# A change to a kernel

A Trainium2 kernel in Tile for eight cores. Each change is traced through the code before it is run; then its result is given, and at the end why.

## The inputs

From the reference program:

~~~python
kernel_name = 'mk_adj_preln_d4_adj_128_38d3dd'
~~~

The reference program's inputs, by name, type and shape, before any split over the cores:

~~~text
x: bfloat16 [64, 256, 128]
adj: bfloat16 [256, 256]
L0_gnn_b_lin: bfloat16 [256]
L0_gnn_a: bfloat16 [256]
L1_gnn_Wi: bfloat16 [128, 128]
L1_gnn_bi: bfloat16 [128]
L1_gnn_We: bfloat16 [256, 1]
L1_gnn_be: bfloat16 [1]
L1_gnn_Wn: bfloat16 [256, 128]
L1_gnn_bn: bfloat16 [128]
L1_gnn_Wm: bfloat16 [256, 128]
L1_gnn_bm: bfloat16 [128]
L2_gnn_q: bfloat16 [128, 128]
L2_gnn_k: bfloat16 [128, 128]
L2_gnn_v: bfloat16 [128, 128]
L3_gnn_w3_w: bfloat16 [128, 256]
L3_gnn_w3_b: bfloat16 [128]
L3_gnn_u3_w: bfloat16 [128, 128]
L3_gnn_u3_b: bfloat16 [128]
L3_gnn_w4_w: bfloat16 [128, 256]
L3_gnn_w4_b: bfloat16 [128]
L3_gnn_w5_w: bfloat16 [128, 256]
L3_gnn_w5_b: bfloat16 [128]
L3_gnn_u5_w: bfloat16 [128, 128]
L3_gnn_u5_b: bfloat16 [128]
~~~

## The kernel

This version passes the check below. Lines that stand in the diff are not repeated here, as marked.

~~~python
import concourse.bass as bass
from concourse import mybir
ALU = mybir.AluOpType
AF = mybir.ActivationFunctionType
AX = mybir.AxisListType
BF = mybir.dt.bfloat16
F32 = mybir.dt.float32
NB = 8
FALLBACK_OVER = 128
N_ACT = 11
N_POOL = [0] * 8
def input_shard_spec():
# ... lines 13 to 41 stand in the diff
    k.Wm = mat("L1_gnn_Wm", 2)
    k.bi = row("L1_gnn_bi")
# ... lines 44 to 50 stand in the diff
    k.w3 = mat("L3_gnn_w3_w", 1)
    k.w4 = mat("L3_gnn_w4_w", 1)
# ... lines 53 to 59 stand in the diff
    ps = k.gps([128, n, 128], BF)
    for i, s in enumerate(src_aps):
        nc.tensor.transpose(ps[:, i, :], s, k.ident[:])
    t = k.const.tile([128, n, 128], BF, name=name)
    nc.vector.tensor_copy(t[:], ps[:])
    return t
def prep0(k):
    nc, sb = k.nc, k.const
    k.ident = sb.tile([128, 128], BF, name="ident")
    nc.gpsimd.memset(k.ident[:], 1.0)
# ... lines 70 to 76 stand in the diff
    a = k.adj
    t = transp(k, [a[:, 0, 0:128], a[:, 1, 0:128], a[:, 0, 128:256], a[:, 1, 128:256]], "adjT")
    k.adjT = t[:].rearrange("p (t s) n -> p t (s n)", t=2)
    k.Wp = sb.tile([128, 2, 256], BF, name="Wp")
    nc.vector.tensor_scalar(k.Wp[:], k.adjT, 0.0, None, op0=ALU.max)
    k.Wn = sb.tile([128, 2, 256], BF, name="Wn_")
    nc.vector.tensor_scalar(k.Wn[:], k.adjT, 0.0, -1.0, op0=ALU.min, op1=ALU.mult)
    k.D = sb.tile([128, 128], BF, name="D")
    nc.vector.tensor_copy(k.D[:], k.ident[:])
    nc.vector.tensor_tensor(k.D[:, 1:128], k.ident[:, 1:128], k.ident[:, 0:127], op=ALU.subtract)
    k.tri = sb.tile([128, 128], BF, name="tri")
    nc.gpsimd.memset(k.tri[:], 1.0)
    nc.gpsimd.affine_select(out=k.tri[:], in_=k.tri[:], compare_op=ALU.is_gt, fill=0.0, base=0, pattern=[[1, 128]], channel_multiplier=-1)
    k.iota = sb.tile([128, 256], F32, name="iota")
    nc.gpsimd.iota(k.iota[:], pattern=[[1, 256]], base=0, channel_multiplier=0, allow_small_or_imprecise_dtypes=True)
    k.eidx = sb.tile([128, 2], F32, name="eidx")
    nc.gpsimd.iota(k.eidx[:], pattern=[[128, 2]], base=0, channel_multiplier=1, allow_small_or_imprecise_dtypes=True)
    k.Z = sb.tile([128, 2, 63], BF, name="Z")
    nc.vector.memset(k.Z[:], 0.0)
    k.ab = sb.tile([128, 2, 2], BF, name="ab")
    nc.vector.tensor_copy(k.ab[:, :, 0], k.a[:])
# ... lines 98 to 104 stand in the diff
    mt = sb.tile([128, 2, 256], F32, name="mt")
    nc.vector.tensor_scalar(mt[:], k.adjT, 0.0, 0.0025, op0=ALU.is_equal, op1=ALU.mult)
    nc.vector.scalar_tensor_tensor(k.maskT[:], k.adjT, 0.5, mt[:], op0=ALU.mult, op1=ALU.add)
    k.We1 = sb.tile([128, 256], BF, name="We1")
    nc.vector.tensor_copy(k.We1[:], k.We[:, 0, 0:1].to_broadcast([128, 256]))
    k.We2 = sb.tile([128, 128], BF, name="We2")
    nc.vector.tensor_copy(k.We2[:], k.We[:, 1, 0:1].to_broadcast([128, 128]))
    k.beh = sb.tile([128, 1], F32, name="beh")
    nc.vector.tensor_scalar(k.beh[:], k.be[:], 0.5, None, op0=ALU.mult)
    qk = transp(k, [k.q[:, 0, :], k.k[:, 0, :]], "qkT")
    gp = k.gps([128, 128], F32)
    nc.tensor.matmul(gp[:], qk[:, 0, :], qk[:, 1, :], start=True, stop=True)
    k.G = sb.tile([128, 128], BF, name="G")
    nc.vector.tensor_copy(k.G[:], gp[:])
    k.WT = sb.tile([128, 3, 128], BF, name="WT")
    for i, w in enumerate((k.w3, k.w4, k.w5)):
        ps = k.gps([128, 128], F32)
        nc.tensor.matmul(ps[:], w[:, 0, 0:128], k.ident[:], start=True, stop=False)
        nc.tensor.matmul(ps[:], w[:, 0, 128:256], k.ident[:], start=False, stop=True)
        nc.vector.tensor_copy(k.WT[:, i, :], ps[:])
    ut = transp(k, [k.u3[:, 0, :], k.u5[:, 0, :]], "UT")
    k.U3T = ut[:, 0, :]
    k.U5h = sb.tile([128, 128], BF, name="U5h")
    nc.vector.tensor_scalar(k.U5h[:], ut[:, 1, :], 0.5, None, op0=ALU.mult)
    k.bz = sb.tile([128, 3], F32, name="bz")
    b = k.b3
    nc.vector.tensor_tensor(k.bz[:, 0:1], b[0][:], b[1][:], op=ALU.add)
# ... lines 132 to 163 stand in the diff
    k.h0T = sb.tile([128, 16 * 128], BF, name="h0T")
    st = sb.tile([128, 16, 6], F32, name="st0")
# ... lines 166 to 185 stand in the diff
    for i in range(2):
        nc.vector.tensor_tensor(g1[:, i, :], hT[:, 1024 * i : 1024 * i + 512], hT[:, 1024 * i + 512 : 1024 * i + 1024], op=ALU.max)
    nc.vector.tensor_tensor(g4[:], g1[:, 0, :], g1[:, 1, :], op=ALU.max)
    hm = sb.tile([128, 1], BF, name="hm")
    nc.vector.reduce_max(hm[:], g4[:], axis=AX.X)
    mx = sp.tile([128, 4], F32, name="mx4")
    for w in range(2):
        for c in range(2):
            ps = k.gps([128, 512], F32)
            nc.tensor.matmul(ps[:], k.Wp[:, w, c * 128 : c * 128 + 128], g4[:], start=True, stop=True)
            nc.vector.reduce_max(mx[:, 2 * w + c : 2 * w + c + 1], ps[:], axis=AX.X)
    dn = k.gps([128, 2, 2], F32)
    for c in range(2):
        s = slice(c * 128, c * 128 + 128)
        nc.tensor.matmul(dn[:, c, 0:1], k.Wn[:, 0, s], hm[:], start=True, stop=False)
        nc.tensor.matmul(dn[:, c, 0:1], k.Wn[:, 1, s], hm[:], start=False, stop=True)
        nc.tensor.matmul(dn[:, c, 1:2], k.Wn[:, 1, s], hm[:], start=True, stop=False)
        nc.tensor.matmul(dn[:, c, 1:2], k.Wp[:, 1, s], hm[:], start=False, stop=True)
    V = nc.vector
    f2 = lambda n: sb.tile([128, 2], F32, name=n)
    up, lo, a2, amb, pos, q2, s2 = (f2(n) for n in ("s_up", "s_lo", "s_a2", "s_amb", "s_pos", "s_q2", "s_s2"))
    V.scalar_tensor_tensor(lo[:], dn[:, :, 0], -1.01, k.blin[:], op0=ALU.mult, op1=ALU.add)
    V.tensor_scalar(a2[:], lo[:], 1e-3, None, op0=ALU.is_lt)
    V.tensor_scalar(amb[:], dn[:, :, 1], 0.0, None, op0=ALU.is_gt)
    V.tensor_tensor(a2[:], a2[:], amb[:], op=ALU.mult)
    V.tensor_scalar(s2[:], lo[:], 1e-3, None, op0=ALU.is_ge)
    V.tensor_tensor(up[:], mx[:, 0:2], mx[:, 2:4], op=ALU.add)
    V.scalar_tensor_tensor(up[:], up[:], 1.01, k.blin[:], op0=ALU.mult, op1=ALU.add)
    V.scalar_tensor_tensor(amb[:], up[:], -1e-3, a2[:], op0=ALU.is_gt, op1=ALU.mult)
    ambb = sb.tile([128, 2], BF, name="ambb")
    V.tensor_copy(ambb[:], amb[:])
    pk = k.gps([128, 4], F32)
    nc.tensor.matmul(pk[:, 0:1], k.tri[:], ambb[:, 0:1], start=True, stop=True)
    nc.tensor.matmul(pk[:, 1:2], k.tri[:], ambb[:, 1:2], start=True, stop=False)
    nc.tensor.matmul(pk[:, 1:2], k.ones[:, 0:128], ambb[:, 0:1], start=False, stop=True)
    nc.tensor.matmul(pk[:, 2:3], k.ones[:, 0:128], ambb[:, 0:1], start=True, stop=False)
    nc.tensor.matmul(pk[:, 2:3], k.ones[:, 0:128], ambb[:, 1:2], start=False, stop=True)
    pks = sb.tile([128, 3], F32, name="pks")
    V.tensor_copy(pks[:], pk[:, 0:3])
    k.Ki = sb.tile([1, 1], mybir.dt.int32, name="Ki")
    V.tensor_copy(k.Ki[:], pks[0:1, 2:3])
    V.scalar_tensor_tensor(q2[:], k.eidx[:], pks[:, 2:3], pks[:, 0:2], op0=ALU.add, op1=ALU.subtract)
    V.tensor_tensor(pos[:], pks[:, 0:2], q2[:], op=ALU.subtract)
    V.tensor_tensor(pos[:], pos[:], amb[:], op=ALU.mult)
    V.tensor_tensor(pos[:], pos[:], q2[:], op=ALU.add)
    P = sb.tile([128, 2, 256], BF, name="Pm")
    for c in range(2):
        V.tensor_scalar(P[:, c, :], k.iota[:], pos[:, c : c + 1], None, op0=ALU.is_equal)
    k.WA = sb.tile([128, 2, 256], BF, name="WA")
    wp = k.gps([128, 2, 256], F32)
    for w in range(2):
        for c in range(2):
            nc.tensor.matmul(wp[:, w, :], k.adj[:, c, w * 128 : w * 128 + 128], P[:, c, :], start=(c == 0), stop=(c == 1))
    V.tensor_copy(k.WA[:], wp[:])
    pc = k.gps([128, 2, 2], F32)
    for o in range(2):
        for c in range(2):
            nc.tensor.matmul(pc[:, o, :], P[:, c, o * 128 : o * 128 + 128], k.ab[:, c, :], start=(c == 0), stop=(c == 1))
    pr = k.gps([1, 256], F32)
    for c in range(2):
        nc.tensor.matmul(pr[:], k.blin[:, c : c + 1], P[:, c, :], start=(c == 0), stop=(c == 1))
    V.tensor_copy(k.Z[:, :, 31:32], pc[:, :, 0:1])
    k.nbA = f2("nbA")
    V.tensor_scalar(k.nbA[:], pc[:, :, 1], -1.0, None, op0=ALU.mult)
    k.brow = sb.tile([1, 256], BF, name="brow")
    nc.scalar.activation(k.brow[:], pr[:], AF.Copy)
    V.tensor_scalar(q2[:], pos[:], 127.5, None, op0=ALU.is_ge)
    V.tensor_tensor(q2[:], q2[:], s2[:], op=ALU.mult)
    V.tensor_scalar(a2[:, 0:1], pks[:, 2:3], 128.5, None, op0=ALU.is_lt)
    c2 = sb.tile([128, 2], BF, name="c2")
    V.scalar_tensor_tensor(c2[:], q2[:], a2[:, 0:1], k.a[:], op0=ALU.mult, op1=ALU.mult)
    gp = k.gps([128, 1], F32)
    for c in range(2):
        nc.tensor.matmul(gp[:], k.adj[:, c, 128:256], k.qa[:, c : c + 1], start=(c == 0), stop=False)
    for c in range(2):
        nc.tensor.matmul(gp[:], k.adj[:, c, 128:256], c2[:, c : c + 1], start=False, stop=(c == 1))
    k.gB = sb.tile([128, 2, 128], BF, name="gB")
    V.tensor_copy(k.gB[:, 0, :], gp[:].to_broadcast([128, 128]))
    V.tensor_tensor(k.gB[:, 1, :], gp[:].to_broadcast([128, 128]), k.gB[:, 0, :], op=ALU.subtract)
def lanes(k, b, o, tag):
    nc, wk = k.nc, k.work
    hT = k.h0T[:, 256 * b : 256 * b + 256]
    v = wk.tile([128, 256], BF, tag="v" + tag, name="v")
    nu = wk.tile([128, 256, 2], BF, tag="nu" + tag, name="nu")
    ps = k.gps([128, 2, 256], F32)
    for w in range(2):
        nc.tensor.matmul(ps[:, w, :], k.WA[:, w, o * 128 : o * 128 + 128], hT, start=True, stop=True)
    nc.vector.tensor_copy(v[:], ps[:, 1, :])
    nc.scalar.activation(
        nu[:].rearrange("p (r k) d -> p r k d", k=8),
        ps[:, 0, :].rearrange("p (k r) -> p r k", k=8).unsqueeze(3).to_broadcast([128, 32, 8, 2]),
        AF.Identity, bias=k.nbA[:, o : o + 1], scale=-1.0)
    return v, nu
def maxblock(eng, M, v, nu, r0, R):
    eng.tensor_tensor(
        M[:].rearrange("p i (j d) -> p i j d", d=2),
        v[:].rearrange("p (j d) -> p j d", d=2).unsqueeze(1).to_broadcast([128, R * 8, 128, 2]),
        nu[:, r0 * 8 : r0 * 8 + R * 8, :].unsqueeze(2).to_broadcast([128, R * 8, 128, 2]),
        op=ALU.max)
def contract(k, E, M, o, r0, R, first=False):
    Mv = M[:].rearrange("p (r t g) j -> p r g t j", t=2, g=4)
    for r in range(r0, r0 + R):
        for g in range(4):
            k.nc.tensor.matmul(
                E[32 * g : 32 * g + 32, :, :], k.Z[:, o, 31 - r : 63 - r], Mv[:, r - r0, g, :, :],
# ... lines 291 to 302 stand in the diff
                maxblock(nc.vector, M, v, nu, r0, 2)
                contract(k, E, M, 1, r0, 2, first=(r0 == 0))
            nc.vector.tensor_copy(k.LB[:, b, :], E[:].rearrange("p t j -> p (t j)"))
def l0_setup(k, b):
    nc, wk = k.nc, k.work
    s = K()
    s.v, s.nu = lanes(k, b, 0, "a")
    hT = k.h0T[:, 256 * b : 256 * b + 256]
    ps = k.gps([128, 2, 128], F32)
    for t in range(2):
        nc.tensor.matmul(ps[:, t, :], hT[:, t * 128 : t * 128 + 128], k.WA[:, 0, 0:128], start=True, stop=False)
        nc.tensor.matmul(ps[:, t, :], k.ones[0:1, 0:128], k.brow[:, 0:128], start=False, stop=True)
    s.uT = wk.tile([128, 2, 128], BF, tag="uT", name="uT")
    nc.vector.tensor_copy(s.uT[:], ps[:])
    return s
def l0_pairs(k, b, s):
    nc = k.nc
    hT2 = k.h0T[:, 256 * b : 256 * b + 256].unsqueeze(1).to_broadcast([128, 2, 256])
    E = k.eps.tile([128, 2, 256], F32, tag="E", name="E")
# ... lines 322 to 331 stand in the diff
            A = k.afp.tile([128, 4, 256], F32, tag=f"A{t}", name="A")
            for q in range(2):
                nc.tensor.matmul(A[:, 2 * q : 2 * q + 2, :], k.WA[:, 1, 0:128], hT2, start=True, stop=True)
            AFT.append(A)
    D4, I4 = (x[:].rearrange("p (k r) -> p k r", r=32) for x in (k.D, k.ident))
    ra = 32 - na
    rp = ra - npl
    jobs = [(i / max(na, 1), "A", ra + i, 1) for i in range(na)]
    jobs += [(i / max(npl, 1), "P", rp + i, 1) for i in range(npl)]
    nd = (rp + RD - 1) // RD
    jobs += [(i / nd, "D", i * RD, min(RD, rp - i * RD)) for i in range(nd)]
    for _, kind, r, R in sorted(jobs):
        if kind == "A":
            M = k.mpool.tile([128, 8, 256], BF, tag="MA", name="MA")
            for t in range(2):
# ... lines 347 to 354 stand in the diff
            maxblock(nc.vector if kind == "D" else nc.gpsimd, M, s.v, s.nu, r, R)
        contract(k, E, M, 0, r, R)
# ... lines 357 to 362 stand in the diff
    P = wk.tile([128, 2, 256], BF, tag="P", name="P")
    sm = sp.tile([128, 2], F32, tag="sm", name="sm")
    for t in range(2):
        nc.scalar.activation(P[:, t, :], E[:, t, :], AF.Exp, bias=mx[:, t : t + 1], scale=0.8, accum_out=sm[:, t : t + 1])
    nc.vector.reciprocal(sm[:], sm[:])
    nc.vector.tensor_scalar(sm[:], sm[:], 0.5, None, op0=ALU.mult)
    pp = k.gps([128, 2, 256], BF)
    for tj in range(2):
        for ti in range(2):
            nc.tensor.transpose(pp[:, tj, ti * 128 : ti * 128 + 128], P[:, ti, tj * 128 : tj * 128 + 128], k.ident[:])
    PT = wk.tile([128, 2, 256], BF, tag="PT", name="PT")
    nc.vector.tensor_copy(PT[:], pp[:])
    O = k.gps([128, 2, 128], F32)
    for ti in range(2):
        for tj in range(2):
            nc.tensor.matmul(O[:, ti, :], PT[:, tj, ti * 128 : ti * 128 + 128], h[:, tj, :], start=(tj == 0), stop=(tj == 1))
# ... lines 379 to 478 stand in the diff
            for t in range(2):
                nc.tensor.matmul(mps[:, i, :], h[:, 2 * i + t, :], k.adjT[:, t, :], start=(t == 0), stop=(t == 1))
        mT = wk.tile([128, 512], BF, tag="mT", name="mT")
        nc.scalar.activation(mT[:], mps[:].rearrange("p i n -> p (i n)"), AF.Copy)
        tz = []
        for w in (1, 0):
            zp = k.gps([128, 512], F32)
            nc.tensor.matmul(zp[:], k.U3T, hT[:], start=True, stop=False)
            nc.tensor.matmul(zp[:], k.WT[:, w, :], mT[:], start=False, stop=True)
            t_ = wk.tile([128, 512], BF, tag=f"tz{w}", name=f"tz{w}")
            nc.scalar.activation(t_[:], zp[:], AF.Tanh, bias=k.bz[:, w : w + 1], scale=0.5)
            tz.append(t_)
        tr, tzz = tz
        q = wk.tile([128, 512], BF, tag="q", name="q")
        nc.vector.tensor_tensor(q[:], tr[:], hT[:], op=ALU.mult)
        hp = k.gps([128, 512], F32)
        nc.tensor.matmul(hp[:], k.WT[:, 2, :], mT[:], start=True, stop=False)
        nc.tensor.matmul(hp[:], k.U5h[:], hT[:], start=False, stop=False)
        nc.tensor.matmul(hp[:], k.U5h[:], q[:], start=False, stop=True)
        hv = wk.tile([128, 512], BF, tag="hv", name="hv")
        nc.scalar.activation(hv[:], hp[:], AF.Tanh, bias=k.bz[:, 2:3])
        nc.vector.tensor_scalar(tzz[:], tzz[:], 0.5, 0.5, op0=ALU.mult, op1=ALU.add)
        nc.vector.tensor_tensor(hv[:], hv[:], hT[:], op=ALU.subtract)
        nc.vector.tensor_tensor(hv[:], tzz[:], hv[:], op=ALU.mult)
        hT2 = k.st3.tile([128, 512], BF, tag="h3T", name="h3T")
        nc.vector.tensor_tensor(hT2[:], hT[:], hv[:], op=ALU.add)
        hT = hT2
        ps = k.gps([128, 4, 128], BF)
        for t in range(4):
            nc.tensor.transpose(ps[:, t, :], hT[:, t * 128 : t * 128 + 128], k.ident[:])
        if step < 4:
# ... lines 510 to 517 stand in the diff
    ev = k.outp.tile([128, 8, 512], BF, name=f"ev{p}")
    with tc.collective(replica_groups=[list(range(8))], shared_outs=[ev[:]], sems=1) as cc:
        (recv,) = cc.sems
        inc = cc.remote_dma_broadcast_einops(ev[:], y[:], remote_sem=recv, repeat="R p f -> S p R f")
        cc.wait_inc(recv, inc, acquire=[ev[:]])
    ov = out[:, :, :].rearrange("(r q i) (t p) d -> q p r (i t) d", r=8, q=4, i=2, p=128)
    for r in range(8):
        eng = nc.sync if r % 2 == 0 else nc.scalar
        eng.dma_start(out=ov[p][:, r, :, :], in_=ev[:, r, :].rearrange("p (a d) -> p a d", d=128))
def kernel(tc, ins, outs):
    k = K()
# ... lines 529 to 545 stand in the diff
                tc.psum_pool(name="afp", bufs=1, reuse_waits="tile") as k.afp,
                tc.psum_pool(name="gps1", bufs=2, reuse_waits="tile") as gp1,
            ):
                k.gps = lambda shape, dt: gp1.tile(shape, dt, tag="g", name="g")
                s = l0_setup(k, 0)
# ... lines 551 to 564 stand in the diff
~~~

## The check

Each version is built for the chip and then run in the instruction-level simulator with its race detector on. The run must end, and the outputs must be finite and agree with the reference within bounds. A version can fail by a data race, a semaphore race, a deadlock, NaN or inf, wrong values, a read of memory that it has not written, or a refusal by the build. The simulator fills memory that was never written with NaN and refuses most reads of bytes that still belong to an earlier tile. Tile gives a tile its slot at its first write; tiles of one tag take their slots in the order in which the code first writes them, while other ready work may be reordered; a deadlock over slots is found when the kernel is built.

## Change 1, to the kernel above

~~~diff
--- before.py
+++ after.py
@@ -13,29 +13,31 @@
     return {"x": (("core_a", "core_b", "hbm"), None, None)}
 class K:
     pass
-def load_weights(k, ins):
+def load_first(k, ins):
     nc, sb = k.nc, k.const
     k.adj = sb.tile([128, 2, 256], BF, name="adj")
-    nc.sync.dma_start(out=k.adj[:], in_=ins["adj"][:, :].rearrange("(t p) m -> p t m", p=128))
     k.xin = sb.tile([128, 16, 128], BF, name="xin")
     xr = ins["x"][:, :, :].rearrange("b (t p) d -> p (b t) d", p=128)
     for q in range(4):
         eng = nc.sync if q % 2 == 0 else nc.scalar
         eng.dma_start(out=k.xin[:, 4 * q : 4 * q + 4, :], in_=xr[:, 4 * q : 4 * q + 4, :])
-    def col(name, n):
-        t = sb.tile([128, n], BF, name="c_" + name)
-        nc.gpsimd.dma_start(out=t[:], in_=ins[name][:].rearrange("(c p) -> p c", p=128))
-        return t
+    nc.sync.dma_start(out=k.adj[:], in_=ins["adj"][:, :].rearrange("(t p) m -> p t m", p=128))
+    k.blin = col(k, ins, "L0_gnn_b_lin", 2)
+    k.a = col(k, ins, "L0_gnn_a", 2)
+def col(k, ins, name, n):
+    t = k.const.tile([128, n], BF, name="c_" + name)
+    k.nc.sync.dma_start(out=t[:], in_=ins[name][:].rearrange("(c p) -> p c", p=128))
+    return t
+def load_rest(k, ins):
+    nc, sb = k.nc, k.const
     def mat(name, chunks):
         t = sb.tile([128, chunks, ins[name].shape[1]], BF, name="m_" + name)
         nc.sync.dma_start(out=t[:], in_=ins[name][:, :].rearrange("(c p) m -> p c m", p=128))
         return t
     def row(name):
         t = sb.tile([1, 128], BF, name="r_" + name)
-        nc.gpsimd.dma_start(out=t[:], in_=ins[name][:].rearrange("(o m) -> o m", o=1))
+        nc.sync.dma_start(out=t[:], in_=ins[name][:].rearrange("(o m) -> o m", o=1))
         return t
-    k.blin = col("L0_gnn_b_lin", 2)
-    k.a = col("L0_gnn_a", 2)
     k.Wi = mat("L1_gnn_Wi", 1)
     k.We = mat("L1_gnn_We", 2)
     k.Wnn = mat("L1_gnn_Wn", 2)
@@ -44,7 +46,7 @@
     k.bn = row("L1_gnn_bn")
     k.bm = row("L1_gnn_bm")
     k.be = sb.tile([128, 1], BF, name="be")
-    nc.gpsimd.dma_start(out=k.be[:], in_=ins["L1_gnn_be"][:].rearrange("(o m) -> o m", o=1).to_broadcast([128, 1]))
+    nc.sync.dma_start(out=k.be[:], in_=ins["L1_gnn_be"][:].rearrange("(o m) -> o m", o=1).to_broadcast([128, 1]))
     k.q = mat("L2_gnn_q", 1)
     k.k = mat("L2_gnn_k", 1)
     k.v = mat("L2_gnn_v", 1)
@@ -53,7 +55,22 @@
     k.w5 = mat("L3_gnn_w5_w", 1)
     k.u3 = mat("L3_gnn_u3_w", 1)
     k.u5 = mat("L3_gnn_u5_w", 1)
-    k.b3 = [col("L3_gnn_" + n, 1) for n in ("w3_b", "u3_b", "w4_b", "w5_b", "u5_b")]
+    k.b3 = [col(k, ins, "L3_gnn_" + n, 1) for n in ("w3_b", "u3_b", "w4_b", "w5_b", "u5_b")]
+def rsqrt(k, y, v, n, tag):
+    V, sp = k.nc.vector, k.small
+    I32 = mybir.dt.int32
+    w = sp.tile([128, n], F32, tag=tag + "w", name="rw")
+    g = sp.tile([128, n], I32, tag=tag + "g", name="rg")
+    t = sp.tile([128, n], F32, tag=tag + "t", name="rt")
+    V.tensor_scalar(w[:], v, 1e-5, None, op0=ALU.add)
+    V.tensor_scalar(g[:], w[:].bitcast(I32), 1, None, op0=ALU.arith_shift_right)
+    V.tensor_scalar(g[:], g[:], -1.0, float(0x5F3759DF), op0=ALU.mult, op1=ALU.add)
+    z = g[:].bitcast(F32)
+    for it in range(3):
+        V.tensor_tensor(t[:], z, z, op=ALU.mult)
+        V.scalar_tensor_tensor(t[:], t[:], -0.5, w[:], op0=ALU.mult, op1=ALU.mult)
+        V.scalar_tensor_tensor(y, t[:], 1.5, z, op0=ALU.add, op1=ALU.mult)
+        z = y
 def transp(k, src_aps, name):
     nc = k.nc
     n = len(src_aps)
@@ -70,7 +87,7 @@
     nc.gpsimd.affine_select(out=k.ident[:], in_=k.ident[:], compare_op=ALU.is_equal, fill=0.0, base=0, pattern=[[-1, 128]], channel_multiplier=1)
     k.id125 = sb.tile([128, 128], BF, name="id125")
     nc.vector.tensor_scalar(k.id125[:], k.ident[:], 1.25, None, op0=ALU.mult)
-    k.ones = sb.tile([128, 256], BF, name="ones")
+    k.ones = sb.tile([128, 512], BF, name="ones")
     nc.vector.memset(k.ones[:], 1.0)
     k.mhalf = sb.tile([128, 16], F32, name="mhalf")
     nc.vector.memset(k.mhalf[:], -0.5)
@@ -98,7 +115,7 @@
     nc.vector.tensor_copy(k.ab[:, :, 1], k.blin[:])
     k.qa = sb.tile([128, 2], BF, name="qa")
     nc.vector.tensor_scalar(k.qa[:], k.a[:], 0.25, None, op0=ALU.mult)
-    k.X = [sb.tile([128, 2, 128], F32, name=f"X{b}") for b in range(NB)]
+    k.X = [sb.tile([128, 4, 128], F32, name=f"X{p}") for p in range(4)]
 def prep1(k):
     nc, sb = k.nc, k.const
     k.maskT = sb.tile([128, 2, 256], BF, name="maskT")
@@ -132,32 +149,41 @@
     nc.vector.tensor_tensor(k.bz[:, 1:2], b[2][:], b[1][:], op=ALU.add)
     nc.vector.tensor_tensor(k.bz[:, 2:3], b[3][:], b[4][:], op=ALU.add)
     nc.vector.tensor_scalar(k.bz[:, 0:2], k.bz[:, 0:2], 0.5, None, op0=ALU.mult)
-    for b in range(NB):
-        nc.gpsimd.tensor_scalar(k.X[b][:], k.xin[:, 2 * b : 2 * b + 2, :], 0.5, None, op0=ALU.add)
-def layernorm(k, b, h_out):
+    k.LB = sb.tile([128, NB, 512], BF, name="LB")
+    nc.gpsimd.memset(k.LB[:], 0.0)
+    for p in range(4):
+        nc.gpsimd.tensor_scalar(k.X[p][:], k.xin[:, 4 * p : 4 * p + 4, :], 0.5, None, op0=ALU.add)
+def layernorm(k, p, h_out, relu):
     nc, sp = k.nc, k.small
-    X = k.X[b]
-    st = sp.tile([128, 2, 6], F32, tag="st", name="st")
-    mv = sp.tile([128, 2, 2], F32, tag="mv", name="mv")
-    for t in range(2):
-        nc.vector.bn_stats(st[:, t, :], X[:, t, :])
-    for t in range(2):
-        nc.vector.bn_aggr(mv[:, t, :], st[:, t, :])
-    rs = sp.tile([128, 2], F32, tag="rs", name="rs")
+    st = sp.tile([128, 4, 6], F32, tag="st", name="st")
+    mv = sp.tile([128, 4, 2], F32, tag="mv", name="mv")
+    X = k.X[p]
+    for c in range(4):
+        nc.vector.bn_stats(st[:, c, :], X[:, c, :])
+    for c in range(4):
+        nc.vector.bn_aggr(mv[:, c, :], st[:, c, :])
+    rs = sp.tile([128, 4], F32, tag="rs", name="rs")
     nc.gpsimd.tensor_scalar(rs[:], mv[:, :, 1], 1e-5, None, op0=ALU.add)
-    nc.gpsimd.tensor_tensor(rs[:], rs[:], k.mhalf[:, 0:2], op=ALU.pow)
-    nm = sp.tile([128, 2], F32, tag="nm", name="nm")
+    nc.gpsimd.tensor_tensor(rs[:], rs[:], k.mhalf[:, 0:4], op=ALU.pow)
+    if not relu:
+        for c in range(4):
+            eng = nc.vector if c < 3 else nc.gpsimd
+            eng.tensor_scalar(h_out[:, c, :], X[:, c, :], mv[:, c, 0:1], rs[:, c : c + 1], op0=ALU.subtract, op1=ALU.mult)
+        return
+    nm = sp.tile([128, 4], F32, tag="nm", name="nm")
     nc.vector.scalar_tensor_tensor(nm[:], mv[:, :, 0], -1.0, rs[:], op0=ALU.mult, op1=ALU.mult)
-    for t in range(2):
-        nc.scalar.activation(h_out[:, t, :], X[:, t, :], AF.Relu, bias=nm[:, t : t + 1], scale=rs[:, t : t + 1])
-def to_feat(k, h, tag, cp):
+    for c in range(4):
+        nc.scalar.activation(h_out[:, c, :], X[:, c, :], AF.Relu, bias=nm[:, c : c + 1], scale=rs[:, c : c + 1])
+def to_feat(k, h, o, relu):
     nc = k.nc
-    ps = k.gps([128, 2, 128], BF)
-    for t in range(2):
+    ps = k.gps([128, 4, 128], BF)
+    for t in range(4):
         nc.tensor.transpose(ps[:, t, :], h[:, t, :], k.ident[:])
-    o = k.work.tile([128, 256], BF, tag=tag, name=tag)
-    cp(o[:], ps[:].rearrange("p t n -> p (t n)"))
-    return o
+    pf = ps[:].rearrange("p t n -> p (t n)")
+    if relu:
+        nc.vector.tensor_scalar(o, pf, 0.0, None, op0=ALU.max)
+    else:
+        nc.vector.tensor_copy(o, pf)
 def prologue(k):
     nc, sp, sb = k.nc, k.small, k.const
     k.h0 = sb.tile([128, 16, 128], BF, name="h0")
@@ -166,20 +192,20 @@
     mv = sb.tile([128, 16, 2], F32, name="mv0")
     rs = sb.tile([128, 16], F32, name="rs0")
     nm = sb.tile([128, 16], F32, name="nm0")
-    for q in range(4):
-        s = slice(4 * q, 4 * q + 4)
-        for t in range(4 * q, 4 * q + 4):
+    for hf in range(2):
+        s = slice(8 * hf, 8 * hf + 8)
+        for t in range(8 * hf, 8 * hf + 8):
             nc.vector.bn_stats(st[:, t, :], k.xin[:, t, :])
-        for t in range(4 * q, 4 * q + 4):
+        for t in range(8 * hf, 8 * hf + 8):
             nc.vector.bn_aggr(mv[:, t, :], st[:, t, :])
-        nc.gpsimd.tensor_scalar(rs[:, s], mv[:, s, 1], 1e-5, None, op0=ALU.add)
-        nc.gpsimd.tensor_tensor(rs[:, s], rs[:, s], k.mhalf[:, s], op=ALU.pow)
+        rsqrt(k, rs[:, s], mv[:, s, 1], 8, "p")
         nc.vector.scalar_tensor_tensor(nm[:, s], mv[:, s, 0], -1.0, rs[:, s], op0=ALU.mult, op1=ALU.mult)
-        ps = k.gps([128, 4, 128], BF)
-        for t in range(4 * q, 4 * q + 4):
-            nc.scalar.activation(k.h0[:, t, :], k.xin[:, t, :], AF.Relu, bias=nm[:, t : t + 1], scale=rs[:, t : t + 1])
-            nc.tensor.transpose(ps[:, t - 4 * q, :], k.h0[:, t, :], k.ident[:])
-        nc.vector.tensor_copy(k.h0T[:, 512 * q : 512 * q + 512], ps[:].rearrange("p t n -> p (t n)"))
+        for q in (2 * hf, 2 * hf + 1):
+            ps = k.gps([128, 4, 128], BF)
+            for t in range(4 * q, 4 * q + 4):
+                nc.scalar.activation(k.h0[:, t, :], k.xin[:, t, :], AF.Relu, bias=nm[:, t : t + 1], scale=rs[:, t : t + 1])
+                nc.tensor.transpose(ps[:, t - 4 * q, :], k.h0[:, t, :], k.ident[:])
+            nc.vector.tensor_copy(k.h0T[:, 512 * q : 512 * q + 512], ps[:].rearrange("p t n -> p (t n)"))
     hT = k.h0T
     g1 = sb.tile([128, 2, 512], BF, name="g1")
     g4 = sb.tile([128, 512], BF, name="g4")
@@ -291,12 +317,10 @@
                 start=(first and r == r0), stop=True, tile_position=(0, 32 * g), skip_group_check=not (first and r == r0))
 def overflow(k):
     nc, tc = k.nc, k.tc
-    k.LB = k.const.tile([128, NB, 512], BF, name="LB")
-    nc.gpsimd.memset(k.LB[:], 0.0)
     kv = nc.values_load(k.Ki[0:1, 0:1], min_val=0, max_val=256)
     with tc.If(kv > FALLBACK_OVER):
         for b in range(NB):
-            v, nu = lanes(k, b, 1, "f")
+            v, nu = lanes(k, b, 1, "a")
             E = k.gps([128, 2, 256], F32)
             for r0 in range(0, 32, 2):
                 M = k.mpool.tile([128, 16, 256], BF, tag="MD", name="MF")
@@ -322,10 +346,9 @@
     s.E = E
     Ef = E[:].rearrange("p t j -> p (t j)")
     nc.tensor.matmul(Ef, k.id125[:], k.adj[:].rearrange("p t j -> p (t j)"), start=True, stop=True)
-    nc.tensor.matmul(Ef, k.ident[:], k.LB[:, b, :], start=False, stop=True, skip_group_check=True)
     for i in range(2):
         nc.tensor.matmul(E[:], k.gB[:, i, :], hT2, start=False, stop=True, skip_group_check=True)
-    na, npl, RD = N_ACT, N_POOL[b], 4
+    na, npl, RD = N_ACT, N_POOL[b], 2
     AFT = []
     if na:
         for t in range(2):
@@ -347,8 +370,9 @@
                 tab = I4 if r == ra else D4
                 for q in range(2):
                     nc.tensor.matmul(
-                        AFT[t][:, 2 * q : 2 * q + 2, :], s.uT[:, t, :], tab[:, 2 * q : 2 * q + 2, r : r + 1].to_broadcast([128, 2, 256]),
-                        start=False, stop=True, skip_group_check=True)
+                        AFT[t][:, 2 * q : 2 * q + 2, :], s.uT[64 * q : 64 * q + 64, t, :],
+                        tab[64 * q : 64 * q + 64, 2 * q : 2 * q + 2, r : r + 1].to_broadcast([64, 2, 256]),
+                        tile_position=(64 * q, 0), start=False, stop=True, skip_group_check=True)
                 nc.scalar.activation(M[:, 4 * t : 4 * t + 4, :], AFT[t][:], AF.Relu)
         else:
             M = k.mpool.tile([128, 8 * R, 256], BF, tag="MD", name="M" + kind)
@@ -357,6 +381,7 @@
 def l0_softmax(k, b, s):
     nc, wk, sp = k.nc, k.work, k.small
     E, h = s.E, k.h0[:, 2 * b : 2 * b + 2, :]
+    nc.tensor.matmul(E[:].rearrange("p t j -> p (t j)"), k.ident[:], k.LB[:, b, :], start=False, stop=True, skip_group_check=True)
     mx = sp.tile([128, 2], F32, tag="mx", name="mx")
     nc.vector.reduce_max(mx[:], E[:], axis=AX.X)
     nc.vector.tensor_scalar(mx[:], mx[:], -0.8, None, op0=ALU.mult)
@@ -379,100 +404,105 @@
     T = wk.tile([128, 2, 128], F32, tag="T0", name="T0")
     for t in range(2):
         nc.scalar.activation(T[:, t, :], O[:, t, :], AF.Tanh, scale=sm[:, t : t + 1])
-    nc.vector.scalar_tensor_tensor(k.X[b][:], T[:], 0.5, k.X[b][:], op0=ALU.mult, op1=ALU.add)
+    X = k.X[b // 2][:, 2 * (b % 2) : 2 * (b % 2) + 2, :]
+    nc.vector.scalar_tensor_tensor(X, T[:], 0.5, X, op0=ALU.mult, op1=ALU.add)
 def elu(k, out, z):
     nc, wk = k.nc, k.work
-    m = wk.tile([128, 256], F32, tag="elm", name="elm")
+    m = wk.tile([128, 512], F32, tag="elm", name="elm")
     nc.vector.tensor_scalar(m[:], z, 0.0, None, op0=ALU.min)
     nc.scalar.activation(m[:], m[:], AF.Exp)
     nc.vector.scalar_tensor_tensor(out, m[:], -1.0, z, op0=ALU.add, op1=ALU.max)
-def stage1(k, b):
+def stage1(k, p):
     nc, wk = k.nc, k.work
-    h = wk.tile([128, 2, 128], BF, tag="h1", name="h1")
-    layernorm(k, b, h)
-    hT = to_feat(k, h, "h1T", nc.vector.tensor_copy)
-    z = k.gps([128, 256], F32)
+    h = wk.tile([128, 4, 128], BF, tag="h", name="h1")
+    layernorm(k, p, h, False)
+    hT = wk.tile([128, 512], BF, tag="hT", name="h1T")
+    to_feat(k, h, hT[:], True)
+    z = k.gps([128, 512], F32)
     nc.tensor.matmul(z[:], k.bi[:], k.ones[0:1, :], start=True, stop=False)
     nc.tensor.matmul(z[:], k.Wi[:, 0, :], hT[:], start=False, stop=True)
-    xhT = wk.tile([128, 256], BF, tag="xhT", name="xhT")
+    xhT = wk.tile([128, 512], BF, tag="xhT", name="xhT")
     elu(k, xhT[:], z[:])
-    ps = k.gps([128, 2, 128], BF)
-    for t in range(2):
+    xh = wk.tile([128, 4, 128], BF, tag="xh", name="xh")
+    ps = k.gps([128, 4, 128], BF)
+    for t in range(4):
         nc.tensor.transpose(ps[:, t, :], xhT[:, t * 128 : t * 128 + 128], k.ident[:])
-    xh = wk.tile([128, 2, 128], BF, tag="xh", name="xh")
-    nc.vector.tensor_copy(xh[:], ps[:])
-    S = k.gps([128, 2, 256], F32)
-    for t in range(2):
-        nc.tensor.matmul(S[:, t, :], k.We2[:], xhT[:], start=True, stop=False)
-        nc.tensor.matmul(S[:, t, :], xhT[:, t * 128 : t * 128 + 128], k.We1[:], start=False, stop=True)
-    tt = wk.tile([128, 2, 256], F32, tag="tt", name="tt")
-    nc.scalar.activation(tt[:], S[:], AF.Tanh, bias=k.beh[:], scale=0.5)
-    eT = wk.tile([128, 2, 256], BF, tag="eT", name="eT")
-    nc.vector.scalar_tensor_tensor(eT[:], tt[:], 1.0, k.maskT[:], op0=ALU.add, op1=ALU.mult)
-    ag = k.gps([128, 2, 256], F32)
-    for t in range(2):
-        nc.tensor.matmul(ag[:, 0, :], xh[:, t, :], eT[:, t, :], start=(t == 0), stop=(t == 1))
-    for t in range(2):
-        nc.tensor.matmul(ag[:, 1, :], k.ones[:, 0:128], eT[:, t, :], start=(t == 0), stop=(t == 1))
-    agT = wk.tile([128, 256], BF, tag="agT", name="agT")
-    nc.scalar.activation(agT[:], ag[:, 0, :], AF.Copy)
-    spT = wk.tile([128, 256], BF, tag="spT", name="spT")
-    nc.vector.tensor_tensor(spT[:], ag[:, 1, :], xhT[:], op=ALU.mult)
-    z2 = k.gps([128, 256], F32)
+    nc.scalar.activation(xh[:], ps[:], AF.Copy)
+    agT = wk.tile([128, 2, 256], BF, tag="agT", name="agT")
+    spT = wk.tile([128, 2, 256], BF, tag="spT", name="spT")
+    for i in range(2):
+        s = slice(256 * i, 256 * i + 256)
+        S = k.gps([128, 2, 256], F32)
+        for t in range(2):
+            o = 256 * i + 128 * t
+            nc.tensor.matmul(S[:, t, :], k.We2[:], xhT[:, s], start=True, stop=False)
+            nc.tensor.matmul(S[:, t, :], xhT[:, o : o + 128], k.We1[:], start=False, stop=True)
+        tt = wk.tile([128, 2, 256], F32, tag="tt", name="tt")
+        nc.scalar.activation(tt[:], S[:], AF.Tanh, bias=k.beh[:], scale=0.5)
+        eT = wk.tile([128, 2, 256], BF, tag="eT", name="eT")
+        nc.vector.scalar_tensor_tensor(eT[:], tt[:], 1.0, k.maskT[:], op0=ALU.add, op1=ALU.mult)
+        ag = k.gps([128, 2, 256], F32)
+        for t in range(2):
+            nc.tensor.matmul(ag[:, 0, :], xh[:, 2 * i + t, :], eT[:, t, :], start=(t == 0), stop=(t == 1))
+        for t in range(2):
+            nc.tensor.matmul(ag[:, 1, :], k.ones[:, 0:128], eT[:, t, :], start=(t == 0), stop=(t == 1))
+        nc.scalar.activation(agT[:, i, :], ag[:, 0, :], AF.Copy)
+        nc.vector.tensor_tensor(spT[:, i, :], ag[:, 1, :], xhT[:, s], op=ALU.mult)
+    z2 = k.gps([128, 512], F32)
     nc.tensor.matmul(z2[:], k.bn[:], k.ones[0:1, :], start=True, stop=False)
-    nc.tensor.matmul(z2[:], k.Wnn[:, 0, :], agT[:], start=False, stop=False)
-    nc.tensor.matmul(z2[:], k.Wnn[:, 1, :], spT[:], start=False, stop=True)
-    rT = wk.tile([128, 256], BF, tag="rT", name="rT")
+    nc.tensor.matmul(z2[:], k.Wnn[:, 0, :], agT[:].rearrange("p i n -> p (i n)"), start=False, stop=False)
+    nc.tensor.matmul(z2[:], k.Wnn[:, 1, :], spT[:].rearrange("p i n -> p (i n)"), start=False, stop=True)
+    rT = wk.tile([128, 512], BF, tag="rT", name="rT")
     elu(k, rT[:], z2[:])
-    y = k.gps([128, 2, 128], F32)
-    for t in range(2):
+    y = k.gps([128, 4, 128], F32)
+    for t in range(4):
         s = slice(t * 128, t * 128 + 128)
         nc.tensor.matmul(y[:, t, :], k.ones[0:1, 0:128], k.bm[:], start=True, stop=False)
         nc.tensor.matmul(y[:, t, :], xhT[:, s], k.Wm[:, 1, :], start=False, stop=False)
         nc.tensor.matmul(y[:, t, :], rT[:, s], k.Wm[:, 0, :], start=False, stop=True)
-    nc.vector.tensor_tensor(k.X[b][:], y[:], k.X[b][:], op=ALU.add)
-def stage2(k, b):
+    nc.vector.tensor_tensor(k.X[p][:], y[:], k.X[p][:], op=ALU.add)
+def stage2(k, p):
     nc, wk, sp = k.nc, k.work, k.small
-    h = wk.tile([128, 2, 128], BF, tag="h2", name="h2")
-    layernorm(k, b, h)
-    hT = to_feat(k, h, "h2T", nc.vector.tensor_copy)
-    g = k.gps([128, 256], F32)
+    h = wk.tile([128, 4, 128], BF, tag="h", name="h2")
+    layernorm(k, p, h, False)
+    hT = wk.tile([128, 512], BF, tag="hT", name="h2T")
+    to_feat(k, h, hT[:], True)
+    g = k.gps([128, 512], F32)
     nc.tensor.matmul(g[:], k.G[:], hT[:], start=True, stop=True)
-    hv = k.gps([128, 2, 128], F32)
-    for t in range(2):
+    gT = wk.tile([128, 512], BF, tag="gT", name="gT")
+    nc.vector.tensor_copy(gT[:], g[:])
+    hv = k.gps([128, 4, 128], F32)
+    for t in range(4):
         nc.tensor.matmul(hv[:, t, :], hT[:, t * 128 : t * 128 + 128], k.v[:, 0, :], start=True, stop=True)
-    gT = wk.tile([128, 256], BF, tag="gT", name="gT")
-    nc.vector.tensor_copy(gT[:], g[:])
-    hvs = wk.tile([128, 2, 129], BF, tag="hvs", name="hvs")
-    nc.vector.memset(hvs[:, :, 128:129], 1.0)
+    hvs = wk.tile([128, 4, 129], BF, tag="hvs", name="hvs")
+    nc.gpsimd.memset(hvs[:, :, 128:129], 1.0)
     nc.scalar.activation(hvs[:, :, 0:128], hv[:], AF.Copy)
-    S = k.gps([128, 2, 256], F32)
-    for t in range(2):
-        nc.tensor.matmul(S[:, t, :], hT[:, t * 128 : t * 128 + 128], gT[:], start=True, stop=True)
-    tt = wk.tile([128, 2, 256], F32, tag="tt2", name="tt2")
-    nc.scalar.activation(tt[:], S[:], AF.Tanh, scale=1.0 / (8.0 * 128.0 ** 0.5))
-    ex = wk.tile([128, 2, 256], BF, tag="ex", name="ex")
-    nc.scalar.activation(ex[:], tt[:], AF.Exp, scale=8.0)
-    at = wk.tile([128, 2, 256], BF, tag="at", name="at")
-    nc.vector.tensor_tensor(at[:], ex[:], k.adjT, op=ALU.mult)
-    y = k.gps([128, 2, 129], F32)
-    for ti in range(2):
-        for tj in range(2):
-            nc.tensor.matmul(y[:, ti, :], at[:, tj, ti * 128 : ti * 128 + 128], hvs[:, tj, :], start=(tj == 0), stop=(tj == 1))
-    rc = sp.tile([128, 2], F32, tag="rc", name="rc")
-    nc.vector.reciprocal(rc[:], y[:, :, 128])
-    for t in range(2):
-        nc.vector.scalar_tensor_tensor(k.X[b][:, t, :], y[:, t, 0:128], rc[:, t : t + 1], k.X[b][:, t, :], op0=ALU.mult, op1=ALU.add)
+    for i in range(2):
+        S = k.gps([128, 2, 256], F32)
+        for t in range(2):
+            o = 256 * i + 128 * t
+            nc.tensor.matmul(S[:, t, :], hT[:, o : o + 128], gT[:, 256 * i : 256 * i + 256], start=True, stop=True)
+        tt = wk.tile([128, 2, 256], F32, tag="tt", name="tt2")
+        nc.scalar.activation(tt[:], S[:], AF.Tanh, scale=1.0 / (8.0 * 128.0 ** 0.5))
+        ex = wk.tile([128, 2, 256], BF, tag="ex", name="ex")
+        nc.scalar.activation(ex[:], tt[:], AF.Exp, scale=8.0)
+        at = wk.tile([128, 2, 256], BF, tag="eT", name="at")
+        nc.vector.tensor_tensor(at[:], ex[:], k.adjT, op=ALU.mult)
+        y = k.gps([128, 2, 129], F32)
+        for ti in range(2):
+            for tj in range(2):
+                nc.tensor.matmul(y[:, ti, :], at[:, tj, ti * 128 : ti * 128 + 128], hvs[:, 2 * i + tj, :], start=(tj == 0), stop=(tj == 1))
+        rc = sp.tile([128, 2], F32, tag="rc", name="rc")
+        nc.vector.reciprocal(rc[:], y[:, :, 128])
+        for t in range(2):
+            X = k.X[p][:, 2 * i + t, :]
+            nc.vector.scalar_tensor_tensor(X, y[:, t, 0:128], rc[:, t : t + 1], X, op0=ALU.mult, op1=ALU.add)
 def stage3(k, p):
     nc, wk = k.nc, k.work
     h = k.st3.tile([128, 4, 128], BF, tag="h3", name="h3")
     hT = k.st3.tile([128, 512], BF, tag="h3T", name="h3T")
-    for i in range(2):
-        layernorm(k, 2 * p + i, h[:, 2 * i : 2 * i + 2, :])
-    ps = k.gps([128, 4, 128], BF)
-    for t in range(4):
-        nc.tensor.transpose(ps[:, t, :], h[:, t, :], k.ident[:])
-    nc.vector.tensor_copy(hT[:], ps[:].rearrange("p t n -> p (t n)"))
+    layernorm(k, p, h, True)
+    to_feat(k, h, hT[:], False)
     for step in range(5):
         mps = k.gps([128, 2, 256], F32)
         for i in range(2):
@@ -510,8 +540,7 @@
             h = k.st3.tile([128, 4, 128], BF, tag="h3", name="h3")
             nc.vector.tensor_copy(h[:], ps[:])
     y = k.outp.tile([128, 512], BF, name=f"y{p}")
-    for i in range(2):
-        nc.vector.tensor_tensor(y[:].rearrange("p (t d) -> p t d", d=128)[:, 2 * i : 2 * i + 2, :], ps[:, 2 * i : 2 * i + 2, :], k.X[2 * p + i][:], op=ALU.add)
+    nc.vector.tensor_tensor(y[:].rearrange("p (t d) -> p t d", d=128), ps[:], k.X[p][:], op=ALU.add)
     return y
 def gather(k, p, y, out):
     nc, tc = k.nc, k.tc
@@ -529,17 +558,15 @@
     k.tc, k.nc = tc, tc.nc
     with (
         tc.tile_pool(name="const", bufs=1) as k.const,
-        tc.tile_pool(name="work", bufs=2) as k.work,
-        tc.tile_pool(name="st3", bufs=5) as k.st3,
         tc.tile_pool(name="small", bufs=6) as k.small,
     ):
-        load_weights(k, ins)
-        with tc.tile_pool(name="mp", bufs=3) as k.mpool:
+        load_first(k, ins)
+        with tc.tile_pool(name="mp", bufs=4) as k.mpool, tc.tile_pool(name="work1", bufs=2) as k.work:
             with tc.psum_pool(name="gps0", bufs=8) as gp:
                 k.gps = lambda shape, dt: gp.tile(shape, dt, tag="g", name="g")
                 prep0(k)
+                load_rest(k, ins)
                 prologue(k)
-                overflow(k)
                 prep1(k)
             with (
                 tc.psum_pool(name="eps", bufs=2, reuse_waits="tile") as k.eps,
@@ -551,14 +578,19 @@
                 for b in range(NB):
                     sn = l0_setup(k, b + 1) if b + 1 < NB else None
                     l0_pairs(k, b, s)
+                    if b == 0:
+                        overflow(k)
                     l0_softmax(k, b, s)
                     s = sn
-        with tc.psum_pool(name="gps2", bufs=8, reuse_waits="tile") as gp2, tc.tile_pool(name="outp", bufs=1, reuse_waits="tile") as k.outp:
+        with (
+            tc.psum_pool(name="gps2", bufs=8, reuse_waits="tile") as gp2,
+            tc.tile_pool(name="outp", bufs=1, reuse_waits="tile") as k.outp,
+            tc.tile_pool(name="work", bufs=4, reuse_waits="tile") as k.work,
+            tc.tile_pool(name="st3", bufs=6, reuse_waits="tile") as k.st3,
+        ):
             k.gps = lambda shape, dt: gp2.tile(shape, dt, tag="g", name="g")
-            for b in range(NB):
-                stage1(k, b)
-            for b in range(NB):
-                stage2(k, b)
             for p in range(4):
+                stage1(k, p)
+                stage2(k, p)
                 y = stage3(k, p)
                 gather(k, p, y, outs[0])
~~~

### Trace

1. Hunks in the order of the diff:
- `load_weights` splits into `load_first` (adj, xin, blin, a) and `load_rest`. `col`, `row` and `be` move from the gpsimd queue to sync.
- New `rsqrt`, with small-pool tags "pw", "pg", "pt".
- `ones` grows to 512 columns. `k.X` becomes four [128,4,128] tiles.
- LB and its memset move into `prep1`. `layernorm` and `to_feat` handle four chunks and take a relu switch.
- `prologue` runs in two halves with `rsqrt`.
- `overflow` uses tag "a" and is called after `l0_pairs(0)`.
- The LB matmul moves to `l0_softmax`. RD goes from 4 to 2.
- The A matmuls contract 64 rows with `tile_position=(64 * q, 0)`.
- `stage1` and `stage2` take pairs p, and tags are merged. Pools are re-nested: work1 bufs 2, mp 4, work 4, st3 6.

2. Is each weight loaded before its reader in program order? `prep0` reads `k.adj`, `k.a`, `k.blin`, all assigned in `load_first`. `prologue` reads adj, blin, a, qa and prep0 products. `k.We`, `k.be`, `k.q`, `k.w3`, `k.b3` are first read in `prep1`, after `load_rest`. Names agree.

3. Is the sync queue legal for these loads? The Trainium skill's DMA page reserves casts for SWDGE, so a float32 source into a BF tile would be refused. The old code already sent x, adj and every `mat` through sync or scalar into BF tiles, which fixes those as bf16. The vector inputs are bfloat16 too, by the list of inputs. `setup_float32` names the draw for all inputs alike, so a separate dtype for vectors is not indicated. Descriptor counts are tiny: a `col` with n=2 has 256 elements over 16 engines.

4. Is `rsqrt` numerically right? w = v + 1e-5 is positive. `g` is w's bits shifted right by an int immediate 1, at most about 2^30. Then -g + 1597463007 is computed in fp32 arithmetic, where integers above 2^24 round. Near 2^30 the step is 64 to 128, a relative error near 1e-5 in the seed. The seed's own error is about 3 percent. Each trip does t = z², t = -0.5·t·w, y = (t+1.5)·z, which is Newton's step. Errors run about 3e-2, 2e-3, 5e-6, then rounding. From trip two z is y, updated in place elementwise with identical access patterns. Shapes are [128,8] against `rs[:, s]` of eight columns. The seed error is harmless.

5. Four-chunk `layernorm`: `mhalf[:, 0:4]` lies inside 16 columns. With relu False, (X - mean)·rs is written for c=0..2 on vector and c=3 on gpsimd, all in SBUF. Relu follows the transpose through `max` with 0; transposing does not mix elements, so the order is immaterial. `stage1` and `stage2` use h only through hT. `stage3` needs the relu on h itself for `mps`, and passes True.

6. A matmuls. Is any nonzero row lost by cutting the contraction to 64? `tab` for q takes columns 32·kk + r, kk = 2q, 2q+1. With N_ACT = 11, ra = 21. For r = 21, ident has its ones at rows 64q+21 and 64q+53. For r = 22, D has rows 64q+21, 64q+22, 64q+53, 64q+54. For r = 31, rows 64q+30, 31, 62, 63. All stay within 64q..64q+63, so nothing is lost.

7. Could the two row tiles meet in one bank? A is 4×256 fp32 = 4 KiB, two banks. q=0 writes elements 0..511, bank 0; q=1 writes 512..1023, bank 1. Each bank is only written by its own row tile, apart from the opening K=128 matmul, whose rows include that tile's. The PSUM page's collision concerns different row tiles in one bank; the TensorE page states matmuls start and complete in program order. uT and tab both start at partition 64q, matching the position; output starts at partition 0. The opening matmul has start=True per bank, so start=False adds. The next trip's write to A follows the Relu read by Tile's dependency.

8. RD = 2: rp = 21, nd = 11; jobs at r = 0, 2, …, 20, the last with R = min(2,1) = 1. M is then [128,8,256], smaller than the tag's slot, and `contract` unpacks "(r t g)" with r=1. Every r from 0 to 20 is covered.

9. LB move. `prep1` zeroes all of LB before any l0 work. `overflow` runs after `l0_pairs(0)` and before `l0_softmax(0)`, so the first LB read follows the possible writes. E then gets its LB term with start=False over bits set by the id125 matmul, which covered the bank. Addition order only changes rounding.

10. Slots in `overflow`. PSUM: eps 2 banks, A0 and A1 2 each, gps1 2, total 8. Inside one trip, `lanes` takes one "g" and E the other; the next trip's ps takes the slot whose reader has finished. Two suffice.

11. Tag "va"/"nua" has two slots. At the call, s0.v and sn.v (b=1) were written; s0.v's last readers are the maxblocks in `l0_pairs(0)`, already issued. Trip 0's v takes s0's slot. Does trip 1 need sn's slot, whose release lies after the If in `l0_pairs(1)`? Under strict rotation that would be a deadlock. The language text says slots come from a free pool, so trip 1 takes the slot trip 0 released, and trips 2 to 7 likewise. sn.v keeps its slot until `l0_pairs(1)`. This closes only as far as the free pool is the rule across the If block; it is the weakest closure here.

12. MD tiles: `MF` is [128,16,256], 8 KiB, equal to the R=2 job; four slots, all earlier users issued before the If.

13. `stage1`: z is [128,512] fp32, one bank; `ones[0:1, :]` now supplies 512 columns. For i=1, t=1, o = 384, the node columns of chunk 3, matching `xh[:, 2*i+t]`. S, ag and y each hold groups that open and close one after another in a bank, so a later start=True clears bits of finished groups only. agT and spT are [128,2,256], flattened to 512. We2 is [128,128], We1 [128,256]: shapes agree.

14. `stage2`: for i=1 the gT slice is 256..511 and hvs chunks 2, 3. gpsimd writes column 128, scalar 0..127, both before the y matmul reads them. y is 1032 bytes, one bank. "tt" and "eT" are shared with `stage1` at equal shape, four slots, and each tile dies within its trip.

15. `stage3` and the end: X[p] is [128,4,128], matching ps and y. `l0_softmax` indexes b=7 as X[3][:, 2:4]. In the space sum, late work is about 20 KiB × 4, st3 12, outp about 36, const near 55, small a few: well below 208 KiB.

16. Interleaving `gather(p)` with `stage1(p+1)`: all eight cores run the same order, and sends for p depend on local y and peers' ev[p] space. A scalar queue parked on the recv wait delays later activations but no peer's send for p depends on them. `ev{p}` names are distinct, so no slot is shared.

17. Weighing: no certain fault was found. The riskiest new access is `lanes(k, b, 1, "a")` while sn holds a slot, closed by the free-pool allocation; a slot deadlock at build would be the first failure if that did not hold. Next come the row-tile matmuls, closed by the distinct banks `2 * q : 2 * q + 2`. The forecast is a pass.

Verdict before the run: it passes the check (chance of passing: 75 in 100).

### Result

The version deadlocked.

~~~text
concourse.bass_interp.DeadlockException: Deadlock detected!
Tile E_2418 (needed by I-2419, InstMatmult from kernel.py::348) is waiting for a slot of tag 'E' (without tag= or offset=, a tile's tag is its name) of pool 'eps' (bufs=2); all of that tag's slots are held by E_2141, E_497.
Tile v_749 (needed by I-748, BassTileConditionalBlock from kernel.py::321) is waiting for a slot of tag 'va' of pool 'work1' (bufs=2); only 1 of that tag's slots is held (by v_483), but this control-flow block can't start until as many are free as its body uses.
Tile A_2422 (needed by I-2423, InstMatmult from kernel.py::357) is waiting for a slot of tag 'A0' of pool 'afp' (bufs=1); all of that tag's slots are held by A_2145.
Tile A_2425 (needed by I-2426, InstMatmult from kernel.py::357) is waiting for a slot of tag 'A1' of pool 'afp' (bufs=1); all of that tag's slots are held by A_2148.
Tile MA_2256 (needed by I-2259, InstActivation from kernel.py::376) is waiting for a slot of tag 'MA' (without tag= or offset=, a tile's tag is its name) of pool 'mp' (bufs=4); all of that tag's slots are held by MA_2172, MA_2193, MA_2214, MA_2235.
If the tiles on a line above must be live at the same time, raise bufs= for their tag or give some of them another tag.
Core 0, ins I-2101, InstMatmult from kernel.py::384 deadlocked waiting for instruction I-917, InstTensorCopy from kernel.py::329 to complete in instruction I-2101
Core 0, ins I-2103, InstTensorReduce from kernel.py::386 deadlocked waiting for instruction I-2101, InstMatmult from kernel.py::384 to complete in instruction I-2103
Core 0, ins I-2104, InstTensorScalarPtr from kernel.py::387 deadlocked waiting for instruction I-2103, InstTensorReduce from kernel.py::386 to complete in instruction I-2104
Core 0, ins I-2107, InstActivation from kernel.py::391 deadlocked waiting for instruction I-2103, InstTensorReduce from kernel.py::386 to complete in instruction I-2107
[cut]
~~~

## Trying a fix

The message says v_749, needed by the BassTileConditionalBlock, waits for tag 'va' of 'work1' (bufs=2): one slot is held by v_483, yet the block starts only when as many are free as its body uses. The body writes eight such tiles, so it likely needs both slots. v_483 is the v of l0_setup(k, 1), called before overflow; its last readers are the maxblocks of l0_pairs(1). Those first write tiles of tag "MD" after the block's `MF` tiles, so that tag's order keeps them behind the block; the LB matmul I-2101 of l0_softmax(0) also waits for it, for I-917, the copy inside the block. The E, A0, A1 and MA lines are later work; the message is cut after the I-2107 line. Step 11 closed this risk wrongly. The line `lanes(k, b, 1, "a")` set it off, and "nua" shares the slip. A repair can give v and nu slots outside the pipeline. Another buffer for "a" may only raise the block's demand; the former tag "f" is enough.

~~~diff
--- before.py
+++ after.py
@@ -321,5 +321,5 @@
     with tc.If(kv > FALLBACK_OVER):
         for b in range(NB):
-            v, nu = lanes(k, b, 1, "a")
+            v, nu = lanes(k, b, 1, "f")
             E = k.gps([128, 2, 256], F32)
             for r0 in range(0, 32, 2):
~~~

Tags "vf" and "nuf" have no user outside the block, so both slots of each are free at its entry. The new slots cost 3 KiB per partition, small beside the pool totals. The block's other demands, "g" and "MD", have only earlier users that finish in l0_setup(1) and l0_pairs(0). The remaining risk is a fault in the rewritten later stages or the gathers that this deadlock hid. Chance of passing: 83 in 100.

The patched version passed the check.

The patched version passed, which confirms that separate lane tags suffice; it was not run on a chip. The patch cures the fault and keeps the overlap and the rest of the change; it gives up 3 KiB per partition. What the forecast says of the users of "g" and "MD" holds only for those before the block: `l0_softmax` and `l0_pairs(1)` use these tags after it. Their sharing is left as it was.

## Why change 1 failed

The deciding rule comes from the message: a control-flow block starts only when as many slots are free as its body uses, so slots that its own trips would hand on do not count as free at entry. Before the change two things protected these lines: `overflow` ran before any `l0_setup`, and its lanes had tag "f".

On a chip. The build stops while the instructions are being ordered, so no program exists and nothing reaches a chip.

The trace in hindsight. Step 11 reached the exact place and closed it wrongly with "trip 1 takes the slot trip 0 released". That treated slots inside a conditional as handed out trip by trip, as in straight code, and it admitted that this held "only as far as the free pool is the rule across the If block". The language text says that an `If` schedules everything inside as a discrete unit, which was a reason to count at the block's entry.

Steps 10 and 12 judged "g" and MD by trips or by earlier users alone. Step 12 passed over block 1's maxblocks, which write MD after the block's `MF` tiles and so keep behind them in that tag's order. Neither tag is named in the message as short of slots, and the patched version, which still shares both, passes: their earlier tiles can be released without anything that follows the block.

To carry over. When a conditional block is moved, or its body is given a shared tag, check for each tag that as many slots as the body uses can be free at the block's entry. A tile written earlier may hold a slot that the block has to find free only if its last reader can run without the block; here the readers of `v_483` could not.
